# A change to a kernel

A Trainium2 kernel in raw Bass. Each change is traced through the code before it is run; then its result is given, and at the end why.

## The inputs

From the reference program:

~~~python
kernel_name = 'mk_adaln_d1_jaxref_r8_cde214'
_drawn_inputs = setup_inputs
def setup_inputs(seed: int=0):
    np.random.seed(seed)
    _w = jnp.asarray
    def _L0_attn_setup():
        import math
        import jax, jax.numpy as jnp
        import numpy as np
        N_HEADS = 16
        D_EMBED = 128
        key = jax.random.key(seed)
        ks = jax.random.split(key, 5)
        b, l, d = (2, 256, D_EMBED)
        return {'x': jax.random.normal(ks[0], (b, l, d), dtype=jnp.float32), 'w_in': jax.random.normal(ks[1], (3 * d, d), dtype=jnp.float32) * 0.02, 'b_in': jax.random.normal(ks[2], (3 * d,), dtype=jnp.float32) * 0.02, 'w_out': jax.random.normal(ks[3], (d, d), dtype=jnp.float32) * 0.02, 'b_out': jax.random.normal(ks[4], (d,), dtype=jnp.float32) * 0.02}
    _L0_attn_in = _L0_attn_setup()
    def _L0_ffn_setup():
        import jax, jax.numpy as jnp
        import numpy as np
        B, S, D, E, F = (2, 256, 128, 14, 256)
        key = jax.random.key(seed)
        k = jax.random.split(key, 4)
        h = jax.random.normal(k[0], (B, S, D), dtype=jnp.float32)
        router_w = jax.random.normal(k[1], (D, E), dtype=jnp.float32) * 0.02
        w1 = jax.random.uniform(k[2], (E, D, F), dtype=jnp.float32, minval=-1.0, maxval=1.0) * float(np.sqrt(6.0 / D))
        w2 = jax.random.uniform(k[3], (E, F, D), dtype=jnp.float32, minval=-1.0, maxval=1.0) * float(np.sqrt(6.0 / F))
        b1 = jnp.zeros((E, F), dtype=jnp.float32)
        b2 = jnp.zeros((E, D), dtype=jnp.float32)
        return {'h': h, 'router_w': router_w, 'w1': w1, 'b1': b1, 'w2': w2, 'b2': b2}
    _L0_ffn_in = _L0_ffn_setup()
    _L0_c = _w((lambda *s: np.random.randn(*s).astype(np.float32) * 0.05)(32, 128))
    _L0_wmod = _w((lambda *s: np.random.randn(*s).astype(np.float32) * 0.05)(128, 6 * 128) * 128 ** (-0.5))
    _d = {'L0_attn_x': _L0_attn_in['x'], 'L0_attn_w_in': _L0_attn_in['w_in'], 'L0_attn_b_in': _L0_attn_in['b_in'], 'L0_attn_w_out': _L0_attn_in['w_out'], 'L0_attn_b_out': _L0_attn_in['b_out'], 'L0_ffn_router_w': _L0_ffn_in['router_w'], 'L0_ffn_w1': _L0_ffn_in['w1'], 'L0_ffn_b1': _L0_ffn_in['b1'], 'L0_ffn_w2': _L0_ffn_in['w2'], 'L0_ffn_b2': _L0_ffn_in['b2'], 'L0_c': _L0_c, 'L0_wmod': _L0_wmod}
    _x0 = _d['L0_attn_x']
    _d['L0_attn_x'] = jax.random.normal(jax.random.fold_in(jax.random.key(seed), 1), (32, 256, 128), dtype=_x0.dtype)
    del _x0
    return _d
def setup_inputs(seed=0):
    import zlib
    import numpy as np
    out = dict(_drawn_inputs(seed))
    spreads = {'L0_ffn_b1': (0.0, 2.0), 'L0_ffn_b2': (0.0, 2.0)}
    factors = {'L0_attn_w_in': 4.175, 'L0_attn_b_in': 8.0, 'L0_attn_w_out': 4.152, 'L0_attn_b_out': 8.0}
    for name, (base, spread) in spreads.items():
        noise = np.random.default_rng([zlib.crc32(name.encode()), seed]).standard_normal(out[name].shape)
        drawn = base * np.exp(spread * noise) if base else spread * noise
        out[name] = jnp.asarray(drawn.astype(out[name].dtype))
    for name, factor in factors.items():
        out[name] = (out[name] * factor).astype(out[name].dtype)
    return out
~~~

## The kernel

This version passes the check below. Parts that the changes do not touch are left out, as marked.

~~~python
from contextlib import ExitStack
import concourse.bass as bass
from concourse import mybir
from concourse.alu_op_type import AluOpType as ALU
F32 = mybir.dt.float32
BF16 = mybir.dt.bfloat16
I32 = mybir.dt.int32
ACT = mybir.ActivationFunctionType
AX_X = mybir.AxisListType.X
ds = bass.ds
P = 128
D = 128
B = 32
L = 256
LT = L // P
T = B * LT
NTOK = B * L
H = 16
DH = D // H
E = 14
F = 256
FH = F // P
SCALE = float(DH) ** -0.5
EPS = 1e-5
PAIRS = 8
RING = 3
HALF = H // 2
assert PAIRS * 4 == LT * H
Q_PART = [0, 1, 2, 0, 1, 0]
K_PART = [0, 0, 0, 1, 1, 2]
COMBOS = len(Q_PART)
ROWS = 8
ROOM = NTOK + P
PAD_AT = E * ROOM
H2, X2, GW, ID = 0, D, 2 * D, 3 * D
ROW = 3 * D + 1
NO_TOKEN = float(1 << 20)
SLOTS = 16
NT = T + E - 1
TURNS = NT // SLOTS
EARLY = 12
EARLY_AT = 24
EARLY_STEP = 2
MAP_AT = EARLY_AT - 7
PRIMED = 4
# ... lines 46 to 52 stand in the diff
X_CHUNKS = [(0, 1), (1, 2), (2, 4), (4, 8)] + [(8 + 2 * n, 10 + 2 * n) for n in range(X_LATE)]
MODROWS = 4
MOD_GA, MOD_SCALE, MOD_SHIFT, MOD_GB = range(MODROWS)
BIAS_PARTS = 3
def need(eng, sem, value):
    if isinstance(value, int) and value <= 0:
        return
    eng.wait_ge(sem, value)
class Steps:
    def __init__(self, eng, sem, held):
        self.eng, self.sem, self.held, self.n = eng, sem, held, 0
    def then(self, ins):
        self.after(self.did(ins))
    def did(self, ins):
        self.n += 1
        ins.then_inc(self.sem, 1)
        return self.n
    def after(self, n, plain=False):
        self.eng.wait_ge(self.sem, n)
        if plain:
            self.plain()
    def plain(self):
        self.eng.sem_inc(self.held, 1)
class Batch:
    def __init__(self, n):
        self.n = n
    def there(self):
        return 0 <= self.n < B
    def ago(self, j):
        return Batch(self.n - j)
    def slot(self, ring):
        return self.n % ring
    def earlier(self, ring):
        return self.n // ring
    def done(self, ahead=0):
        return min(self.n + 1 + ahead, B)
class Group:
    def __init__(self, n):
        self.n = n
        self.batches = (2 * n, 2 * n + 1) if n < PAIRED else (PAIRED + n,)
        self.tiles = slice(2 * LT - LT * len(self.batches), 2 * LT)
    def at(self, b):
        first = self.tiles.start + LT * self.batches.index(b)
        return slice(first, first + LT)
def group_of(b):
    return Group(b // 2 if b < 2 * PAIRED else b - PAIRED)
PAIRED = 14
GROUPS = B - PAIRED
RING_MOD = 8
RING_ROWS = 6
RING_H = 6
def marking(b):
    return Group(b.n // 2 - 2) if b.n % 2 == 0 and 4 <= b.n < 2 * PAIRED + 2 else None
def placing(b):
    return Group(b.n // 2 - 2) if b.n % 2 == 1 and 5 <= b.n < 2 * PAIRED + 2 else None
def whole(b):
    return Group(b.n - 2 * PAIRED - 2 + PAIRED - 1) if b.n >= 2 * PAIRED + 2 else None
def leaving(b):
    late = b.n - 2 * PAIRED - 2
    return (b.n - 5,) if late < 0 else (b.n - 5 + late, b.n - 4 + late)
PADS = [(0, 6), (6, 8), (8, 10), (10, 12), (12, 14), (14, E + 1)]
def over_batches(iteration, drain):
    for k in range(B):
        iteration(Batch(k))
    drain()
def in_range(j):
    return 0 <= j < NT
def over_tiles(step, begin, lag):
    for j in range(begin, NT + lag):
        step(j, j % SLOTS, j // SLOTS)
def map_reload(j):
    return EARLY <= j < NT and (j - EARLY) % SLOTS == 0
def early_slots(b):
    first = EARLY_STEP * (b.n - EARLY_AT)
    return range(first, first + EARLY_STEP) if 0 <= first < EARLY else ()
def build_adaln_attention_moe(nc, x, w_qkv, b_qk, b_v, w_out, b_out, router_w, w1x, w2, b2, c_t, wmod,
                              ident, before, expert_row, first_row, tile_numbers, token_numbers, out):
    with ExitStack() as ctx:
        def sb(name, shape, dt=F32):
            return ctx.enter_context(nc.sbuf_tensor(name, shape, dt))
# ... lines 133 to 141 left out
        parts_dram = dram("parts_dram", (2, 2, 3, P, L), BF16)
# ... lines 143 to 146 left out
        before_s = sb("before_s", [P, P], BF16)
# ... lines 148 to 178 left out
        q_stack = [sb(f"q_stack{p}", [P, HALF, L], BF16) for p in range(2)]
        k_stack = [sb(f"k_stack{p}", [P, HALF, L], BF16) for p in range(2)]
# ... lines 181 to 186 left out
        h_t = [sb(f"h_t{r}", [P, L]) for r in range(RING_H)]
        qk = sb("qk", [P, 2, L])
        rest = sb("rest", [P, 2, L])
        parts = sb("parts", [P, 2, 2, 3, L], BF16)
# ... lines 191 to 194 left out
        att_t = sb("att_t", [P, L])
        mod_b = [sb(f"mod_b{r}", [P, MODROWS, D]) for r in range(RING_MOD)]
        w_gated = sb("w_gated", [P, D])
        opt_t = sb("opt_t", [P, L])
        h_scaled = sb("h_scaled", [P, LT, D])
        h2_t = sb("h2_t", [P, L])
# ... lines 201 to 243 left out
        scores = ps("scores", [P, RING, 1024])
        side_a = ps("side_a", [P, 512])
        side_b = ps("side_b", [P, 512])
        xhat_p = side_a[:, 0:L]
        att_p = side_a[:, 0:L]
        v_p = side_a[:, L:2 * L]
        x2_p = side_a[:, 0:L]
        h2_turn = side_b[:, 0:L]
        logit_p = side_b[:, L:L + LT * E]
        rank_p = side_b[:, L + 32:L + 32 + (2 * LT + 1) * E].rearrange("p (t e) -> p t e", e=E)
        first_qk = [scores[:, 2, 512:512 + L], scores[:, 1, 0:L]]
        hidden = [scores[:, 2, m * 512:m * 512 + F] for m in range(2)]
        expert_out = [scores[:, 0, m * 512:m * 512 + D] for m in range(2)]
        map_out = [side_a[0:1, n * NT:n * NT + NT] for n in range(2)]
        mask_p = side_a[:, L:L + NT]
        turned = [scores[:, 1, m * 512:m * 512 + P] for m in range(2)]
# ... lines 260 to 306 left out
        exped = sem("exped")
# ... lines 308 to 348 left out
        y_biased = sem("y_biased")
# ... lines 350 to 374 left out
        def load_stacks_by(eng, p, sides):
            for side in sides:
                to, part_of = ((q_stack, Q_PART), (k_stack, K_PART))[side]
# ... lines 378 to 381 left out
        def _(sp):
# ... lines 383 to 442 left out
            def iteration(b):
# ... lines 444 to 469 left out
                if b.ago(-2).there():
                    parts_landed(b.ago(-2))
                    sp.wait_ge(scored, PAIRS * b.n + PAIRS)
# ... lines 473 to 487 left out
        def _(pool):
# ... lines 489 to 495 left out
            for stack in (q_stack[1], k_stack[1]):
# ... lines 497 to 537 left out
            def weigh_rows(b):
# ... lines 539 to 541 left out
                steps.then(pool.tensor_scalar(rows[r][:, :, ID:ROW].bitcast(I32), token_id[:, :].rearrange("p (t o) -> p t o", o=1),
                                              L * b.n + L, None, ALU.add))
# ... lines 544 to 606 left out
            over_tiles(store, FIRST, 0)
        @block.scalar
        def _(act):
# ... lines 610 to 615 left out
            def exp_pair(b, i):
                act.wait_ge(maxed, PAIRS * b.n + i + 1)
                p, buf = b.slot(2), scores[:, (PAIRS * b.n + i) % RING, :]
                t, g = i // 4, i % 4 * 2
                for k in range(4):
                    n = t * H + k // 2 * HALF + g + k % 2
                    last = act.activation(buf[:, k * L:k * L + L], buf[:, k * L:k * L + L], ACT.Exp,
                                          bias=neg_max[:, p, n:n + 1], accum_out=exp_sum[:, p, n:n + 1])
                last.then_inc(exped, 1)
# ... lines 625 to 631 left out
            def iteration(b):
                for i in range(PAIRS):
# ... lines 634 to 647 left out
            def drain():
# ... lines 649 to 654 left out
                for n in range(FIRST):
# ... lines 656 to 662 left out
            def tile(j, s, turn):
                if in_range(j):
                    copy_x(j)
                if in_range(j - AT_W1):
                    gelu(j - AT_W1)
# ... lines 668 to 689 left out
            over_tiles(tile, PRIMED, AT_W1)
        @block.tensor
        def _(pe):
# ... lines 693 to 695 left out
            for n in range(2):
                last = pe.matmul(scores[:, 1, n * 512:n * 512 + B], wmod_s[:, n * D:n * D + D], silu, start=True, stop=True)
            last.then_inc(mod_done, 1)
            def late_mod():
                pe.wait_ge(wmod_late_loaded, 16)
                for n in range(2):
                    last = pe.matmul(scores[0:B, 0, n * 512:n * 512 + 3 * D], silu, wmod_s[:, n * 3 * D:(n + 1) * 3 * D], start=True, stop=True)
# ... lines 703 to 710 left out
            def project_q(b):
# ... lines 712 to 715 left out
                pe.matmul(side_b[:, 0:L], w_qk_s[:, 0, :], h_t[b.slot(RING_H)][:, :], start=True, stop=True)
            def project_k(b):
                pe.matmul(side_b[:, L:2 * L], w_qk_s[:, 1, :], h_t[b.slot(RING_H)][:, :], start=True, stop=True).then_inc(qk_done, 1)
            def score(b, i):
                p, c = b.slot(2), (PAIRS * b.n + i) % RING
                if i == 0:
                    pe.wait_ge(stacked[p], 16 * LOADS_STACK * b.earlier(2) + 16 * LOADS_STACK)
                need(pe, exped, PAIRS * b.n + i - RING + 1)
                t, g = i // 4, i % 4 * 2
                for j in range(2):
                    for e in range(2):
                        r = slice(64 * e, 64 * e + 64)
                        at = e * 512 + j * L
                        last = pe.matmul(scores[:, c, at:at + L], q_stack[p][r, g + j, t * P:t * P + P],
                                         k_stack[p][r, g + j, :], start=True, stop=True)
# ... lines 731 to 739 left out
            def project_v(b):
                pe.wait_ge(att_t_ready, b.done())
                pe.matmul(v_p, w_qkv_s[:, 2, :], h_t[b.slot(RING_H)][:, :], start=True, stop=True).then_inc(v_done, 1)
            def project_out(b):
                pe.wait_ge(opt_t_ready, b.done())
                pe.wait_ge(gated, b.done())
                if b.n == 0:
                    pe.wait_ge(bias_loaded, 16)
                for t in range(LT):
                    to = x2_p[:, t * P:t * P + P]
                    pe.matmul(to, ones_s[0:BIAS_PARTS, :], bias_rows[:, b.n, :], start=True, stop=False, skip_group_check=True)
                    last = pe.matmul(to, opt_t[:, t * P:t * P + P], w_gated[:, :], start=False, stop=True, skip_group_check=True)
                last.then_inc(projected, 1)
            def turn_h2(b):
                pe.wait_ge(h2_ready, b.done())
                pe.wait_ge(qk_ready, b.done(4))
                if not b.ago(-4).there():
                    need(pe, counted, b.n - PAIRED)
                for t in range(LT):
                    last = pe.transpose(h2_turn[:, t * P:t * P + P], rows[b.slot(RING_ROWS)][:, t, H2:H2 + D], ident_s[:, :])
                last.then_inc(h2_turned, 1)
# ... lines 761 to 766 left out
            def rank(g, taken):
# ... lines 768 to 773 left out
                pe.matmul(blocks(rank_p, low, total + 1), before_s[:, :], blocks(one_hot, low, total + 1),
                          start=True, stop=False, skip_group_check=True)
                for k in range(1, total - low + 1):
                    last = pe.matmul(blocks(rank_p, low + k, total + 1), ones_s[:, :], blocks(one_hot, low, total + 1 - k),
                                     start=False, stop=(k == total - low), skip_group_check=True)
                last.then_inc(ranked, 1)
            pe.wait_ge(weights_scaled, 3)
            pe.wait_ge(b_qk_loaded, 16)
            pe.matmul(scores[:, 2, 0:2], ident_qk[:, :], b_qk_s[:, 0, :], start=True, stop=True).then_inc(b_qk_turned, 1)
            turn_x(Batch(0))
            pe.wait_ge(h_ready, 1)
            pe.matmul(first_qk[0], w_qk_s[:, 0, :], h_t[0][:, :], start=True, stop=True).then_inc(first_q_done, 1)
            pe.matmul(first_qk[1], w_qk_s[:, 1, :], h_t[0][:, :], start=True, stop=True).then_inc(qk_done, 1)
            late_mod()
            turn_x(Batch(1))
            project_q(Batch(1))
            project_k(Batch(1))
            pe.wait_ge(b_taken, 1)
            pe.wait_ge(mod_taken, 2)
            pe.wait_ge(w_in_loaded, 16 * LOADS_IN)
            def iteration(b):
                score(b, 0)
                if placing(b):
                    rank(placing(b), b.n - 2)
                score(b, 1)
                if b.ago(2).there():
                    project_out(b.ago(2))
                score(b, 2)
                if whole(b):
                    rank(whole(b), b.n - 2)
                if b.ago(-2).there():
                    turn_x(b.ago(-2))
                score(b, 3)
                score(b, 4)
                if b.ago(-2).there():
                    project_q(b.ago(-2))
                    project_k(b.ago(-2))
                score(b, 5)
                if b.ago(1).there():
                    turn_att(b.ago(1))
                score(b, 6)
                if b.ago(2).there():
                    turn_h2(b.ago(2))
                score(b, 7)
                if b.ago(1).there():
                    project_v(b.ago(1))
                if b.ago(2).there():
                    route(b.ago(2))
            experts = []
            def load_experts(at, n):
                experts.extend(load_many(pe, expert_now, at, n, 0, E - 1))
            def turn_map():
                pe.wait_ge(map_set, 1)
                for n in range(2):
                    pe.matmul(map_out[n], map_f[:, 4 + n:5 + n], ident_s[0:NT, 0:NT], start=True, stop=True)
                pe.matmul(mask_p, ones_s[0:NT, :], overlap[:, :], start=True, stop=True).then_inc(map_turned, 1)
            def turn_tile(j):
                s = j % SLOTS
                pe.wait_ge(rows_loaded[s], 16 * (j // SLOTS) + 16)
                need(pe, x_t_ready, j - 1)
                pe.transpose(turned[s % 2], rows_in[s][:, H2:H2 + D], ident_s[:, :]).then_inc(x_turned, 1)
            def expand(n):
                pe.wait_ge(x_t_ready, n + 1)
                pe.wait_ge(w1_ready, n + 1)
                need(pe, hid_ready, n - 1)
                for f in range(FH):
                    last = pe.matmul(hidden[n % 2][:, f * P:f * P + P], w1_e[:, n % BUFS, f * P:f * P + P],
                                     x_t[:, n % BUFS, :], start=True, stop=True)
                last.then_inc(hid_done, 1)
            def contract(n):
                pe.wait_ge(hid_ready, n + 1)
                need(pe, y_biased, n - 1)
                for f in range(FH):
                    last = pe.matmul(expert_out[n % 2], hid[:, n % BUFS, f, :], w2_s[:, ds(experts[n], 1), f, :],
                                     start=(f == 0), stop=(f == FH - 1))
                last.then_inc(y_done, 1)
            def tile(j, s, turn):
                if map_reload(j):
                    if j == EARLY:
                        pe.wait_ge(map_ready, 1)
                    load_experts(j, min(SLOTS, NT - j))
                if j == MAP_TURNED:
# ... lines 856 to 893 stand in the diff
        @block.vector
        def _(dve):
            steps = Steps(dve, dve_steps, dve_held)
            dve.memset(mv[:, :, :, :], 1.0)
            for stack in (q_stack[0], k_stack[0]):
                dve.memset(stack[:, :, :], 0.0).then_inc(stacks_set, 1)
            dve.wait_ge(exp_c, 1)
            steps.then(dve.tensor_scalar(silu_s[:, 0, :], silu_s[:, 0, :], 1.0, None, ALU.add))
            steps.then(dve.reciprocal(silu_s[:, 1, :], silu_s[:, 0, :]))
            dve.tensor_tensor(silu_s[:, 2, :], c_s[:, :], silu_s[:, 1, :], ALU.mult).then_inc(silu_done, 1)
            step = {}
            def sums_of_rows(src, bn, key):
                for t in range(LT):
                    last = dve.bn_stats(bn[:, t, :], src(t))
                step[key] = steps.did(last)
            def x_row(b, t):
                return x_s[:, ds(LT * b.n + t, 1), :].rearrange("p t d -> p (t d)")
            def x2_row(b, t):
                return rows[b.slot(RING_ROWS)][:, t, X2:X2 + D]
            def stats_x(b):
                for n, chunk in enumerate(X_CHUNKS):
                    if b.n == chunk[0]:
                        dve.wait_ge(x_loaded[n], 16)
                sums_of_rows(lambda t: x_row(b, t), bn1, "x")
            def stats_x2(b):
                dve.wait_ge(x2_ready, b.done())
                steps.plain()
                sums_of_rows(lambda t: x2_row(b, t), bn2, "rows")
            def means(of_x, of_rows, taken=0):
                if of_x:
                    need(dve, xhat1_ready, taken)
                    steps.after(step["x"], plain=True)
                    for t in range(LT):
                        last = dve.bn_aggr(mv[:, 0, t, :], bn1[:, t, :])
                if of_rows:
                    steps.after(step["rows"], plain=True)
                    for t in range(LT):
                        last = dve.bn_aggr(mv[:, 1, t, :], bn2[:, t, :])
                last.then_inc(stats, 1)
            def scale_h2(b, count):
                dve.wait_ge(stats, count)
                steps.plain()
                dve.wait_ge(h2_ready, b.n)
                for t in range(LT):
                    step["scaled"] = steps.did(dve.scalar_tensor_tensor(
                        out=h_scaled[:, t, :], in0=x2_row(b, t), scalar=mv[:, 1, t, 0:1], in1=mod_b[b.slot(RING_MOD)][:, MOD_SCALE, :],
                        op0=ALU.subtract, op1=ALU.mult))
            def shift_h2(b, count):
                dve.wait_ge(rstd_ready, count)
                steps.after(step["scaled"])
                for t in range(LT):
                    last = dve.scalar_tensor_tensor(
                        out=rows[b.slot(RING_ROWS)][:, t, H2:H2 + D], in0=h_scaled[:, t, :], scalar=rstd[:, 1, LT + t:LT + t + 1],
                        in1=mod_b[b.slot(RING_MOD)][:, MOD_SHIFT, :], op0=ALU.mult, op1=ALU.add)
                last.then_inc(h2_ready, 1)
            def make_h(b):
                dve.wait_ge(xhat1_turned, b.done())
                dve.tensor_scalar(h_t[b.slot(RING_H)][:, :], xhat_p, scale_a[:, ds(b.n, 1)], shift_a[:, ds(b.n, 1)],
                                  ALU.mult, ALU.add).then_inc(h_ready, 1)
            def take_qk(b):
                dve.wait_ge(qk_done, b.done())
                need(dve, parts_ready, b.n)
                dve.tensor_tensor(qk[:, :, :], side_b[:, :].rearrange("p (s t) -> p s t", s=2),
                                  b_qk_s[:, 1, :].rearrange("p (s o) -> p s o", o=1).broadcast_to([P, 2, L]), ALU.add).then_inc(qk_ready, 1)
            def row_max(b, i):
                dve.wait_ge(scored, PAIRS * b.n + i + 1)
                t, g = i // 4, i % 4 * 2
                to = neg_max[:, b.slot(2), t * H:t * H + H].rearrange("p (e g) -> p e g", e=2)[:, :, g:g + 2]
                dve.tensor_reduce(to, scores[:, (PAIRS * b.n + i) % RING, :].rearrange("p (e j m) -> p e j m", e=2, j=2),
                                  AX_X, ALU.max, negate=True).then_inc(maxed, 1)
            def invert_sums(b):
                dve.wait_ge(exped, PAIRS * b.n + PAIRS)
                need(dve, att_ready, b.n)
                dve.reciprocal(inverse[:, :], exp_sum[:, b.slot(2), :]).then_inc(inverted, 1)
            def take_att(b):
                dve.wait_ge(att_turned, b.done())
                dve.tensor_copy(att_t[:, :], att_p).then_inc(att_t_ready, 1)
            def weigh_values(b):
                dve.wait_ge(v_done, b.done())
                dve.scalar_tensor_tensor(out=opt_t[:, :], in0=v_p, scalar=b_v_s[:, 0:1], in1=att_t[:, :],
# ... lines 974 to 1038 left out
            def weigh_rows(b):
# ... lines 1040 to 1043 left out
                steps.then(dve.tensor_scalar(rows[r][:, :, ID:ROW].bitcast(I32), token_id[:, :].rearrange("p (t o) -> p t o", o=1),
                                             L * b.n + L, None, ALU.add))
# ... lines 1046 to 1058 left out
            dve.tensor_copy(shift_a[:, :], scores[:, 1, 0:B])
            steps.then(dve.tensor_scalar(scale_a[:, :], scores[:, 1, 512:512 + B], 1.0, None, ALU.add))
# ... lines 1061 to 1071 left out
            dve.tensor_scalar(b_qk_s[:, 1, 0:1], scores[:, 2, 0:1], SCALE, None, ALU.mult)
            dve.tensor_copy(b_qk_s[:, 1, 1:2], scores[:, 2, 1:2]).then_inc(b_taken, 1)
# ... lines 1074 to 1087 left out
            def take_mod():
                dve.wait_ge(mod_done, 2)
                for n in range(2):
                    dve.tensor_copy(mod_s[:, n * 3 * D:(n + 1) * 3 * D], scores[0:B, 0, n * 512:n * 512 + 3 * D]).then_inc(mod_taken, 1)
# ... lines 1092 to 1120 left out
            dve.tensor_copy(before_s[:, :], before_f[:, :])
# ... lines 1122 to 1133 left out
            def prepare_rows():
                dve.tensor_scalar(partition[:, 1:2], partition[:, 0:1], float(L), None, ALU.add)
# ... lines 1136 to 1180 left out
            def iteration(b):
# ... lines 1182 to 1255 left out
                elif ahead.there():
# ... lines 1257 to 1275 left out
                if b.n == MAP_AT + 1:
                    early_below()
                if b.n == MAP_AT + 2:
                    early_reach()
                if b.n == MAP_AT + 3:
                    early_rows()
                if b.n == MAP_AT + 5:
                    early_done()
                row_max(b, 7)
                if b.n == 0:
                    gated_bias_low()
                if tail.there():
                    weigh_values(tail)
                if norm.there():
                    take_logits(norm)
            experts = []
            def load_experts(at, n):
                experts.extend(load_many(dve, expert_now, at, n, 0, E - 1))
            def map_counts():
                dve.wait_ge(counted, GROUPS)
                steps.then(dve.scalar_tensor_tensor(out=early_i[:, 0, :], in0=next_row[0:NT, :], scalar=float(P - 1), in1=sums_of[:, 3, :],
                                                    op0=ALU.add, op1=ALU.subtract))
                steps.then(dve.tensor_scalar(early_i[:, 1, :], early_i[:, 0, :], P.bit_length() - 1, None, ALU.arith_shift_right))
                steps.then(dve.tensor_copy(n_full, early_i[:, 1, :]))
                each = n_full.rearrange("p (o e) -> p o e", o=1).broadcast_to([NT, E, E])
                steps.then(dve.tensor_tensor(tiles_below[:, :, :], below_it[:, :, :], each, ALU.mult))
                steps.then(dve.tensor_reduce(n_below, tiles_below[:, :, :], AX_X, ALU.add))
                step["map"] = steps.did(dve.tensor_tensor(n_upto, n_below, n_full, ALU.add))
            def map_rows():
                steps.after(step["map"])
                dve.scalar_tensor_tensor(out=sums_of[:, 2, :], in0=n_upto, scalar=-float(P), in1=next_row[0:NT, :],
                                         op0=ALU.mult, op1=ALU.add)
                tile = tile_no[:, 1:2].rearrange("p (a o) -> p a o", o=1).broadcast_to([NT, 2, E])
                steps.then(dve.tensor_tensor(in_expert[:, 0:2, :], tile, early_f[:, 1:3, :], ALU.is_ge))
                steps.then(dve.tensor_tensor(in_expert[:, 2, :], in_expert[:, 0, :], in_expert[:, 1, :], ALU.subtract))
                steps.then(dve.tensor_tensor(map_p[:, :, :], in_expert[:, 2:3, :].broadcast_to([NT, 4, E]), sums_of[:, :, :], ALU.mult))
                step["map"] = steps.did(dve.tensor_reduce(map_f[:, 0:4], map_p[:, :, :], AX_X, ALU.add))
            def map_columns():
                steps.after(step["map"])
                dve.tensor_copy(map_f[:, 4:5], map_f[:, 1:2])
                steps.then(dve.scalar_tensor_tensor(out=map_f[:, 5:6], in0=map_f[:, 0:1], scalar=tile_no[:, 0:1], in1=map_f[:, 2:3],
                                                    op0=ALU.mult, op1=ALU.add))
                steps.then(dve.scalar_tensor_tensor(out=map_f[:, 6:7], in0=map_f[:, 3:4], scalar=-float(PAD_AT), in1=map_f[:, 5:6],
                                                    op0=ALU.add, op1=ALU.subtract))
                dve.tensor_scalar(overlap[:, :], ident_s[0:NT, 0:NT], map_f[:, 6:7], 0.0, ALU.mult, ALU.max).then_inc(map_set, 1)
            def take_map():
                dve.wait_ge(map_turned, 1)
                dve.tensor_copy(expert_now[:, EARLY:NT], map_out[0][:, 0:NT - EARLY])
                dve.tensor_scalar(tile_row[:, EARLY:NT], map_out[1][:, 0:NT - EARLY], float(PAD_AT), None, ALU.add)
                dve.tensor_scalar(mask_i[:, :], mask_p, partition[:, 1:2], NO_TOKEN, ALU.is_gt, ALU.mult).then_inc(map_ready, 1)
                dve.wait_ge(map_ready, 1)
                steps.plain()
            def fetch_w1(j):
                need(dve, hid_ready, j - BUFS + 1)
                dve.tensor_copy(w1_e[:, j % BUFS, :], w1x_s[:, ds(experts[j], 1), :].rearrange("p o f -> p (o f)")).then_inc(w1_ready, 1)
            def bias_y(n):
                k = n % SLOTS
                dve.wait_ge(y_done, n + 1)
                dve.tensor_tensor(y_biased_s[:, k % 2, :], expert_out[k % 2],
                                  b2_s[:, ds(experts[n], 1), :].rearrange("p o d -> p (o d)"), ALU.add).then_inc(y_biased, 1)
                if n >= EARLY:
                    dve.tensor_tensor(ids_s[:, k:k + 1], rows_in[k][:, ID:ROW].bitcast(I32), mask_i[:, n - EARLY:n - EARLY + 1], ALU.add)
            def gate_y(n):
                k = n % SLOTS
                dve.wait_ge(y_biased, n + 1)
                dve.tensor_tensor(y_gated_s[:, k % 2, :], y_biased_s[:, k % 2, :], rows_in[k][:, GW:GW + D],
                                  ALU.mult).then_inc(y_gated, 1)
            def out_y(n):
                k = n % SLOTS
                dve.wait_ge(y_gated, n + 1)
                dve.tensor_tensor(out_s[k][:, :], y_gated_s[:, k % 2, :], rows_in[k][:, X2:X2 + D], ALU.add).then_inc(out_ready, 1)
            def whole_y(n):
                bias_y(n)
                gate_y(n)
                out_y(n)
            def tile(j, s, turn):
                if map_reload(j):
                    load_experts(j, min(SLOTS, NT - j))
                if j == MAP_TURNED:
                    take_map()
# ... lines 1356 to 1364 stand in the diff
                    if in_range(j):
# ... lines 1366 to 1376 stand in the diff
                routed, one, other = group_of(B - 3), group_of(B - 2), group_of(B - 1)
                highest(routed)
                compare(routed)
                candidates(routed)
                choose(routed)
                mark(routed)
                dve.wait_ge(early_known, 32)
                dve.wait_ge(w_moe_loaded, 16 * LOADS_MOE)
                steps.plain()
                load_experts(0, PRIMED)
                fetch_w1(0)
                residual(norm)
                stats_x2(norm)
                means(False, True)
                invert_sums(last)
                find_place(routed)
                count_rows(routed)
                own_place(routed)
                note_place(routed)
                weigh(routed)
                invert_weight(routed)
                scale_h2(norm, B + 4)
                fetch_w1(1)
                shift_h2(norm, B + 4)
                weigh_values(last)
                take_h2(norm)
                weigh_rows(last.ago(2))
                for j in range(FIRST, PRIMED):
                    fetch_w1(j)
                residual(last)
                stats_x2(last)
                means(False, True)
                compare_last(norm)
                candidates(one)
                choose(one)
                mark(one)
                scale_h2(last, B + 5)
                find_place(one)
                count_rows(one)
                shift_h2(last, B + 5)
                whole_y(0)
                weigh(one)
                invert_weight(one)
                own_place(one)
                note_place(one)
                take_h2(last)
                weigh_rows(norm)
                whole_y(1)
                compare_last(last)
                candidates(other)
                choose(other)
                mark(other)
                weigh(other)
                invert_weight(other)
                find_place(other)
                count_rows(other)
                own_place(other)
# ... lines 1434 to 1440 stand in the diff
    import numpy as np
    w_in = inp["L0_attn_w_in"].reshape(H, 3, DH, D)
    b_in = inp["L0_attn_b_in"].reshape(H, 3, DH)
    w1 = inp["L0_ffn_w1"].transpose(1, 0, 2)
    b1 = inp["L0_ffn_b1"].reshape(E, FH, P).transpose(2, 0, 1)
    experts = np.arange(E)
    arrays = {
        "x": inp["L0_attn_x"],
        "w_qkv": w_in.transpose(3, 1, 0, 2).reshape(D, 3, D),
        "b_qk": b_in[:, 0:2].transpose(0, 2, 1).reshape(D, 2),
        "b_v": b_in[:, 2].reshape(1, D),
        "w_out": inp["L0_attn_w_out"].T,
        "b_out": inp["L0_attn_b_out"].reshape(1, D),
        "router_w": inp["L0_ffn_router_w"],
        "w1x": np.concatenate([w1, b1], axis=2),
        "w2": inp["L0_ffn_w2"].reshape(E, FH, P, D).transpose(2, 0, 1, 3),
        "b2": inp["L0_ffn_b2"].reshape(1, E * D),
        "c_t": inp["L0_c"].T,
        "wmod": inp["L0_wmod"],
        "ident": np.eye(P, dtype=np.float32),
        "before": np.triu(np.ones((P, P)), 1).astype(np.float32),
        "expert_row": np.concatenate([E - experts, experts, experts * ROOM]).astype(np.float32).reshape(1, 3 * E),
        "first_row": (experts * ROOM).astype(np.float32).reshape(1, E),
        "tile_numbers": np.stack([P * np.arange(NT) - PAD_AT, np.arange(NT)], axis=1).astype(np.float32),
        "token_numbers": np.arange(-L, 0, dtype=np.int32).reshape(LT, P).T,
    }
    return {k: np.ascontiguousarray(v) for k, v in arrays.items()}
def kernel(**inputs):
    import concourse.bacc as _bacc
    import numpy as _np
    from concourse.bass_utils import run_bass_kernel_spmd as _run
    arrays = _laid_out({k: _np.asarray(v) for k, v in inputs.items()})
    nc = _bacc.Bacc("TRN2", target_bir_lowering=False, num_devices=1)
    feeds, args = {}, []
    for name, a in arrays.items():
        feeds[f"in_{name}_dram"] = a
        args.append(nc.dram_tensor(f"in_{name}_dram", a.shape, mybir.dt.from_np(a.dtype), kind="ExternalInput").ap())
    args.append(nc.dram_tensor("out_0_dram", (B, L, D), F32, kind="ExternalOutput").ap())
    build_adaln_attention_moe(nc, *args)
    r = _run(nc, [feeds], core_ids=[0])
    return r.results[0]["out_0_dram"]
~~~

## The check

Each version is built for the chip and then run in the instruction-level simulator with its race detector on. The run must end, and the outputs must be finite and agree with the reference within bounds. A version can fail by a data race, a semaphore race, a deadlock, NaN or inf, wrong values, a read of memory that it has not written, or a refusal by the build. The simulator fills memory that was never written with NaN and refuses most reads of bytes that still belong to an earlier tile.

## Change 1, to the kernel above

~~~diff
--- before.py
+++ after.py
@@ -46,7 +46,7 @@
 FIRST = 2
 LATE = 3
 AT_W1, AT_W2, AT_OUT = 2, 4, 5
-MAP_TURNED = 8
+MAP_TURNED = 9
 BUFS = 4
 W1X = F + FH
 X_LATE = 12
@@ -856,38 +856,52 @@
                     turn_map()
                 if in_range(j):
                     turn_tile(j)
-                if FIRST < j - AT_W1 < NT:
+                if PRIMED <= j - AT_W1 < NT:
                     expand(j - AT_W1)
                 if PRIMED < j < 2 * PRIMED:
                     contract(j - AT_W2 + 1)
                 elif j > 2 * PRIMED:
                     contract(j - AT_W2)
+            def keep_busy(c, n):
+                for _ in range(n):
+                    pe.matmul(scores[:, c, 0:2 * L], before_s[:, :], k_stack[(B - 1) % 2][:, 0:2, :], start=True, stop=True)
             def drain():
                 last = Batch(B - 1)
                 project_out(last.ago(1))
                 rank(group_of(B - 3), B - 2)
-                pe.wait_ge(exped, PAIRS * B)
+                pe.wait_ge(exped, PAIRS * B - 2)
                 turn_tile(0)
                 turn_tile(1)
+                pe.wait_ge(exped, PAIRS * B - 1)
+                keep_busy(2, 1)
                 pe.wait_ge(early_known, 32)
                 pe.wait_ge(w_moe_loaded, 16 * LOADS_MOE)
                 expand(0)
+                pe.wait_ge(exped, PAIRS * B)
+                keep_busy(0, 1)
                 turn_att(last)
+                keep_busy(0, 2)
+                project_v(last)
+                keep_busy(0, 2)
+                turn_h2(last.ago(1))
+                keep_busy(0, 1)
+                project_out(last)
                 load_experts(0, PRIMED)
-                project_v(last)
-                turn_h2(last.ago(1))
-                project_out(last)
                 expand(1)
                 contract(0)
                 route(last.ago(1))
                 turn_tile(2)
+                contract(1)
                 rank(group_of(B - 2), B - 1)
-                contract(1)
                 turn_tile(3)
+                keep_busy(2, 2)
                 turn_h2(last)
                 expand(2)
                 route(last)
+                expand(3)
                 load_experts(PRIMED, EARLY - PRIMED)
+                pe.wait_ge(y_biased, 1)
+                keep_busy(0, 4)
                 rank(group_of(B - 1), B)
             over_batches(iteration, drain)
             over_tiles(tile, PRIMED, AT_W2)
@@ -1356,9 +1370,11 @@
                 n = j - AT_W2
                 if n < FIRST:
                     fetch_w1(j)
-                elif n < PRIMED:
+                elif n <= PRIMED:
                     whole_y(n)
                     fetch_w1(j)
+                    if n == FIRST:
+                        map_counts()
                 else:
                     if in_range(n):
                         bias_y(n)
@@ -1366,11 +1382,11 @@
                         fetch_w1(j)
                     if in_range(n):
                         gate_y(n)
-                    if n > PRIMED:
+                    if n > PRIMED + 1:
                         out_y(n - 1)
-                if n == PRIMED - 2:
+                if n == PRIMED - 1:
                     map_rows()
-                if n == PRIMED - 1:
+                if n == PRIMED:
                     map_columns()
             def drain():
                 last, norm = Batch(B - 1), Batch(B - 2)
@@ -1434,7 +1450,6 @@
                 note_place(other)
                 weigh_rows(last)
                 load_experts(PRIMED, EARLY - PRIMED)
-                map_counts()
             over_batches(iteration, drain)
             over_tiles(tile, PRIMED, AT_OUT)
 def _laid_out(inp):
~~~

### Trace

1. The hunks, in order.
 - `MAP_TURNED` goes from 8 to 9. It selects the j of `turn_map` (PE) and `take_map` (DVE).
 - PE `tile`: `expand` now starts at n = 4 instead of n = 3.
 - New `keep_busy(c, n)`: matmuls into `scores[:, c, 0:512]`, reading `before_s` and `k_stack[1]`.
 - PE `drain`: the `exped` wait is split into 254, 255 and 256. `load_experts(0, PRIMED)` moves below `project_out(last)`. `contract(1)` moves above the rank of group B-2. `expand(3)` is added, and so is a wait on `y_biased` for 1.
 - DVE `tile`: `whole_y` now covers n = 2..4, `map_counts` runs at n = 2, `map_rows` at 3, `map_columns` at 4, and `out_y(n-1)` from n = 6. `map_counts` leaves the drain.

2. Banks. `scores` is [P, 3, 1024] fp32, so slot c holds two 2 KiB banks; call them 2c and 2c+1. `turned` is banks 2 and 3, `hidden` banks 4 and 5, `expert_out` banks 0 and 1. `side_a` and `side_b` are two more. The Trainium skill's PSUM page says two engines on one bank and quadrant collide even at different columns, so every check below is by bank.

3. Is `exped >= 254` enough for `turn_tile(0)` and `turn_tile(1)`? The count covers pairs 0..253. Pair 253 sits in slot 253 % 3 = 1, pair 254 in slot 2, pair 255 in slot 0. The transposes write banks 2 and 3. ScalarE may still be in slots 2 and 0, and the `row_max` of 253 preceded its exp through `maxed`. In the loop, `need(pe, exped, PAIRS * b.n + i - RING + 1)` frees a slot by the same count, so `exped` alone is the release.

4. `keep_busy(2, 1)` writes bank 4 after `exped >= 255`, when pair 254 is finished. `expand(0)` then writes `hidden[0]` in bank 4 on the same engine; MATMULs start and complete in program order. Pair 255, possibly still active, uses banks 0 and 1 only.

5. `keep_busy(0, ...)` after `exped >= 256` writes bank 0, whose last user was pair 255. The next user is `contract(0)`, also on PE, with `start=True` for f = 0. No other engine reads bank 0 until `y_done` reaches 1, and that increment follows the filler.

6. Can `keep_busy(2, 2)` hit bank 4 while gelu(0) reads it? `contract(0)` waited `hid_ready >= 1` and `contract(1)` waited `hid_ready >= 2`, both earlier on PE. Gelu(0) is over, and `expand(2)` overwrites bank 4 afterwards.

7. `keep_busy(0, 4)` follows `pe.wait_ge(y_biased, 1)`. `bias_y(0)` read bank 0 and carries that increment. `bias_y(1)` may be reading bank 1, which is untouched. `contract(2)` at j = 5 rewrites bank 0.

8. Operands of the filler: `before_s` is [P, P] bf16. `k_stack[1][:, 0:2, :]` is [P, 2, 256] bf16, so N = 512 and the output is exactly one bank. The pool loop names `k_stack[1]` for preparation, and score(31) waits `stacked[1]` before reading both 64-row halves. A later stack load would be for batch 33, excluded by `b.ago(-2).there()`. `before_s` was already read by earlier ranks. Values are finite, and nobody consumes the products.

9. Does the PE drain cycle with DVE? `turn_att`, `project_v`, `turn_h2(norm)`, `project_out(last)`, `expand(1)`, `contract(0)` and `route(norm)` keep their relative order. The register load only needs `early_known`, waited for above it, and its first use is `contract(0)`, after the load.

10. `contract(1)` before the rank of group 16: it needs `hid_ready >= 2`, that is gelu(1) on ScalarE. If ScalarE put gelu(1) behind work needing DVE's `find_place(one)`, this would cycle. Those ScalarE drain lines are left out. In the printed DVE order, `find_place(one)` precedes `shift_h2(last)`, `whole_y(0)` and `weigh(one)`. The rstd for `last` needs `means`, which comes earlier. Nothing printed closes a cycle.

11. `turn_h2(last)` needs `counted >= 31 - 14 = 17`. Group_of(30) is group 16, so `count_rows(one)` gives the 17th count after its rank, which PE issues earlier. `h2_ready` 32 comes from `shift_h2(last)` next, so this wait is met.

12. `expand(3)` needs `x_t_ready >= 4`, `w1_ready >= 4` and `hid_ready >= 2`. `fetch_w1(2)` and `fetch_w1(3)` stand before DVE `residual(last)`. ScalarE's loop starts with `copy_x(4)`, so copy 3 belongs to its drain, after `turn_tile(3)`. Its exact place is left out. Bank 5 is free because gelu(1) ended. PE `tile` starts at `expand(4)` (j = 6), so `hid_done` has no gap or repeat.

13. Wait on `y_biased` 1: DVE reaches `whole_y(0)` after `shift_h2(last)`. It depends on `contract(0)`, the rank of group 16 and `route(norm)`, all earlier on PE. The rank of group 17 comes after, and DVE wants it only at `find_place(other)`. That closes without a loop.

14. DVE `tile` by hand.
 - j = 4, 5: fetch 4 and 5, needing `hid_ready` 1 and 2.
 - j = 6: `whole_y(2)` on PE's contract(2) (j = 5), then fetch 6 and `map_counts`.
 - j = 7: `whole_y(3)` on contract(3) (j = 6), fetch 7, `map_rows`.
 - j = 8: `whole_y(4)` on contract(4) (j = 7), fetch 8 with `hid_ready >= 5`, `map_columns`, which raises `map_set`.
 - PE's contract(4) needs `y_biased >= 3`, given at DVE j = 6; its expand(5) needs `w1_ready` 6, given at j = 5.
 - j = 9: PE `turn_map`, DVE `take_map`.
 Had `MAP_TURNED` stayed at 8, `take_map` would stand ahead of `map_columns`; 9 keeps set before turned.

15. Output order: `whole_y(4)` includes `out_y(4)`; n = 5 issues none; n = 6 issues `out_y(5)`; a middle trip n = 40 issues `out_y(39)`; the last, j = 81, n = 77, issues `out_y(76)`. Each tile goes out once. `bias_y(6)` overwrites `y_biased_s[0]`, last read by `gate_y(4)`, completed through `out_y(4)`'s wait on `y_gated` 5. For `bias_y(7)`, `out_y(5)` waits on 6.

16. The map chain: `map_counts` waits `counted >= 18` and sets `step["map"]`, which `map_rows` awaits; `map_columns` awaits the next. Intervening fetches and y work name none of `early_i`, `sums_of` or `map_f`. `counted` 18 came in the drain, so `next_row` is final.

17. Is the map late for tile 12? PE waits `map_ready` at j = 12, and DVE reloads at j = 12 after `take_map` at 9. Tiles 4..11 use the experts loaded in the drain, and `mask_i` is first read at n = 12 (j = 16). Turn_tile(9) needs an early row tile, not the map. Row loading lines are left out.

18. Weighing: no printed line breaks. The riskiest new access is the filler in bank 4 beside the gelus, closed by `pe.wait_ge(hid_ready, n + 1)` in `contract(0)`. The leftover risk is a cycle through the unseen ScalarE drain order for gelu(1) or copy 3. The forecast is a pass.

Verdict before the run: it passes the check (chance of passing: 85 in 100).

### Result

The version passed the check. It also gave the right result on a Trainium2 chip.

## Why change 1 passed

A near version deadlocked:

~~~text
DeadlockException: Deadlock detected!
simulate(): machine quiescent with 11 timeline(s) still parked — deadlock:
  Core 0: PE waits for DVE, DVE waits for PE.
  Core 0: PE is stuck at I-7514 (EventSemaphore, just before kernel.py:774): y_biased (Sem232) is 0 and must be >= 1. DVE I-11701 (TensorTensor, kernel.py:1348) would add 1, but comes 6 instructions after I-11693, where DVE is stuck; 76 more instructions would add to it.
  Core 0: DVE is stuck at I-11693 (TensorTensor, kernel.py:1036): ranked (Sem192) is 16 and must be >= 17. PE I-7518 (Matmult, kernel.py:777) would add 1, but comes 4 instructions after I-7514, where PE is stuck; 1 more instruction would add to it.
[cut]
~~~

From that version to this one:

~~~diff
--- before.py
+++ after.py
@@ -893,8 +893,7 @@
                 turn_tile(2)
                 contract(1)
-                pe.wait_ge(y_biased, 1)
                 rank(group_of(B - 2), B - 1)
                 turn_tile(3)
-                keep_busy(0, 2)
+                keep_busy(2, 2)
                 turn_h2(last)
                 expand(2)
@@ -902,4 +901,5 @@
                 expand(3)
                 load_experts(PRIMED, EARLY - PRIMED)
+                pe.wait_ge(y_biased, 1)
                 keep_busy(0, 4)
                 rank(group_of(B - 1), B)
~~~

The place most likely to break is the PE drain, where the filler matmuls of `keep_busy(0, 4)` are ordered by a wait on DVE work. `pe.wait_ge(y_biased, 1)` is met only by `bias_y(0)` inside `whole_y(0)`. In the DVE drain that call stands after `find_place(one)` and `count_rows(one)`. Their bodies are left out, but by the message DVE needs the 17th `ranked` increment before it reaches `whole_y(0)`, and that increment comes from `rank(group_of(B - 2), B - 1)`; the natural place for it is `find_place(one)`.

The near version put the wait ahead of that rank. Its message shows the cycle: PE parked with `y_biased` at 0, DVE parked with `ranked` at 16 needing 17, and PE I-7518, which would add it, 4 instructions behind the wait.

In the passing version the rank of group 16, `turn_h2(last)`, `route(last)` and `expand(3)` precede the wait. By then `contract(0)` is long issued, so `whole_y(0)` can run. Only the rank of group 17 follows, and DVE wants it for the placing of `other`, which the printed drain puts after `whole_y(0)`.

The wait still guards `keep_busy(0, 4)`, which writes the bank that `bias_y(0)` reads; the Trainium skill's PSUM page makes such an overlap a collision. The filler issued before the wait moved to slot 2, hence `keep_busy(2, 2)`. Its bank was released by gelu(0), whose `hid_ready` `contract(0)` awaited. The deciding rule comes from the code: a wait must not precede, on its own engine, work that its increment depends on.

The trace in hindsight. The forecast was right. Step 13 decided it: it placed `whole_y(0)` after what needs the rank of group 16 and before what needs the rank of group 17, the order that the near version broke. Steps 6 and 7 closed the two fillers by bank. Steps 14 to 16 recount correctly, from `take_map` at j = 9 to `out_y(76)` at j = 81. Steps 10 and 12 rested on left-out ScalarE lines for gelu(1) and copy 3; the completed run settles that those lines close no cycle. The chip run gave the right result too, though it does not prove each bank order separately.

To carry over. When a wait is added or moved in one engine's drain, find the instruction that increments its semaphore and list what the other engine must pass first; each such item must be issued ahead of the wait. Where a filler writes a PSUM bank before that wait, check which engine last read the bank and what orders it.
